# A change to a kernel

A Trainium2 kernel in raw Bass. Each change is traced through the code before it is run; then its result is given, and at the end why.

## The inputs

The reference program's inputs, by name, type and shape:

~~~text
L0_attn_Z_in: float32 [4, 256, 256]
L0_attn_A_l: float32 [32, 32]
L0_attn_r_l: float32 [1]
L0_attn_B_l: float32 [32, 32]
L0_attn_C_l: float32 [32, 32]
L0_ffn_rn_pre1: float32 [256]
L0_ffn_rn_pre2: float32 [256]
L0_ffn_rn_post1: float32 [256]
L0_ffn_rn_post2: float32 [256]
L0_ffn_rn_post: float32 [256]
L0_ffn_w_gate: float32 [256, 1024]
L0_ffn_w_up: float32 [256, 1024]
L0_ffn_w_down: float32 [1024, 256]
L0_ffn_router_w: float32 [256, 8]
L0_ffn_router_scale: float32 [256]
L0_ffn_per_expert_scale: float32 [8]
L0_ffn_we_gate: float32 [8, 256, 128]
L0_ffn_we_up: float32 [8, 256, 128]
L0_ffn_we_down: float32 [8, 128, 256]
L1_attn_w_dkv: float32 [128, 256]
L1_attn_w_q: float32 [256, 256]
L1_attn_w_uk: float32 [256, 128]
L1_attn_w_uv: float32 [256, 128]
L1_attn_w_o: float32 [256, 256]
L1_ffn_wg: float32 [256, 8]
L1_ffn_w1: float32 [8, 128, 256]
L1_ffn_w2: float32 [8, 256, 128]
~~~

## The kernel

This version passes the check below. Parts that the changes do not touch are left out, as marked.

~~~python
from collections import namedtuple
from contextlib import ExitStack
import concourse.bass as bass
from concourse import mybir
F32 = mybir.dt.float32
F32R = mybir.dt.float32r
U32 = mybir.dt.uint32
ALU = mybir.AluOpType
ACT = mybir.ActivationFunctionType
AX = mybir.AxisListType
P = 128
D = 256
# ... lines 13 to 15 left out
BLK = BT * P
KC = D // P
E = 8
J0 = 8
U0 = J0 + E
U1 = E
# ... lines 22 to 25 left out
HEADS = 16
HD = D // HEADS
SLOT = 32
SEQ = 256
LAG = 2
STAGES = ["ffn0", "attn0", "ffn0", "ffn1", "attn1", "ffn1"]
NORMS = [(0, 0), (0, 1), (1, 0), (2, 0), (1, 1), (2, 1), (3, 0), (3, 1), (4, 0), (4, 1), (5, 0), (5, 1)]
# ... lines 33 to 36 left out
PAIRS = HEADS // 2
PAIR = 2 * HD
K_ROWS = 3 * PAIR
ONE_COL = K_ROWS + 4
GROUP = 4
TURN = 6
SUM = 12
OUT_STEPS = (27, 29, 32, 34, 36, 38)
V_STEPS = (25, 41)
# ... lines 46 to 54 stand in the diff
N_SETUP = 6
def program(nc, x_in, w0, w1, wr, pre, posts, att0, r0, ident_in, cap_in, iota_in, wa, rows_in, zeros_in, bias_in, split_out, out,
            stages=STAGES):
    with ExitStack() as ctx:
        def sb(name, shape, dt=F32):
            return ctx.enter_context(nc.sbuf_tensor(name, shape, dt))
        def sem(name):
            return ctx.enter_context(nc.semaphore(name))
        ps = ctx.enter_context(nc.psum_tensor("ps", [P, 8, 512], F32))
        x = sb("x", [P, TILES, D])
        z2 = sb("z", [P, 2, BT, D])
        zh = sb("zh", [P, KC, BLK], F32R)
        zl = sb("zl", [P, KC, BLK], F32R)
# ... lines 68 to 80 left out
        gel = sb("gel", [P, 2, BLK])
        act32 = sb("act32", [P, 2, BLK])
        ah = sb("ah", [P, NA, BLK], F32R)
        al = sb("al", [P, NA, BLK], F32R)
# ... lines 85 to 98 left out
        small = sb("small", [SA, BLK])
# ... lines 100 to 128 left out
        wa_h = sb("wa_h", [P, WA], F32R)
        wa_l = sb("wa_l", [P, WA], F32R)
        bias = sb("bias", [P, 3 * P])
        ch = sb("ch", [P, BLK], F32R)
        cl = sb("cl", [P, BLK], F32R)
        qh = sb("qh", [P, 2, BLK], F32R)
        ql = sb("ql", [P, 2, BLK], F32R)
# ... lines 136 to 148 stand in the diff
                    for a, q in ((ah, qh), (al, ql))]
        mark = sb("mark", [P, 1])
        nmin = sb("nmin", [P, 2, 4, 2])
        rec = sb("rec", [P, 2, HEADS])
        x_in_s = [sem(f"x_loaded{b}") for b in range(3)]
        ident_s = sem("ident_loaded")
        pre_s = sem("pre_weights_loaded")
        const_s = sem("consts_loaded")
        stage_s = [sem(f"stage_loaded{i}") for i in range(NST)]
        out_s = sem("out_stored")
        x_half_s = sem("x_first_tiles_done")
# ... lines 160 to 201 left out
        x_s = [sem(f"x_done{b}") for b in range(2)]
# ... lines 203 to 206 left out
        mt_s = sem("attn0_mt")
        px_s = sem("attn0_px")
        sc_ps_s = sem("attn0_scores_in_psum")
        att_s = sem("attn0_relu")
        attz_s = sem("attn0_corner")
        xz_s = sem("attn0_xz")
        o0_s = sem("attn0_out_in_psum")
# ... lines 214 to 225 stand in the diff
        wah_s = sem("attn1_weights_hi")
        wal_s = sem("attn1_weights_lo")
        q_ps = sem("q_in_psum")
        qh_s = sem("q_hi")
        ql_s = sem("q_lo")
        c_ps = sem("ckv_in_psum")
        ch_s = sem("ckv_hi")
# ... lines 233 to 235 left out
        kl_s = sem("k_lo")
# ... lines 237 to 245 left out
        t_ps = sem("scores_t_in_psum")
# ... lines 247 to 259 left out
        plan, blocks = [], {"ffn0": 0, "ffn1": 0, "attn1": 0}
        chain = [(s, kind) for s, kind in enumerate(stages) if kind != "attn0"]
        for i, (s, kind) in enumerate(chain):
            p = NORMS.index((s, 0))
            plan.append(Stage(s, kind, p, NORMS.index((s, 1)) - p, blocks[kind],
                              chain[i - 1][1] if i else None, chain[i + 1][1] if i + 1 < len(chain) else None,
                              blocks["ffn0"], blocks["ffn1"]))
            blocks[kind] += 2
        f0, norms = blocks["ffn0"], len(NORMS)
        routed = {}
        for st in plan:
            if st.kind.startswith("ffn"):
                for b in range(2):
                    routed[st.kind, st.k + b] = len(routed)
# ... lines 274 to 281 left out
        def units(st, b, kind):
            return {"ffn0": U0, "ffn1": U1}[kind] * ({"ffn0": st.d0, "ffn1": st.d1}[kind] + b * (st.kind == kind))
        def before(st, b):
            return st.kind if b else st.before
        attn1_p = [st.p for st in plan if st.kind == "attn1"][0]
        blocks_before_attn1 = [st.d1 for st in plan if st.kind == "attn1"][0] if "attn1" in stages else 0
        def prepare_at(st, b):
            return 5 if b == 0 else 4
        last_ffn0 = max(st.s for st in plan if st.kind == "ffn0")
# ... lines 291 to 302 left out
        def head(hd):
            return hd // 2 % SLOTS, hd % 2
        def pair_scores(gp):
            bank = ps[:, gp % 2, :]
            return bank[:, 0:SEQ], bank[:, SEQ:2 * SEQ], ps[:, MISC_BANK, 0:SEQ]
        def turned_bank(hd):
            return 3 + hd % 2
# ... lines 310 to 312 left out
        def _(sp):
            def load_x(b):
                parts = 1 if b else 2
                for i in range(parts):
                    lo, hi = BT * b + BT * i // parts, BT * b + BT * (i + 1) // parts
                    sp.dma_start(x[:, lo:hi, :], x_in[P * lo:P * hi, :].rearrange("(t p) d -> p t d", p=P))\
                      .then_inc(x_in_s[2 * i + b], 16)
            def store(lo, hi):
                sp.dma_start(out[P * lo:P * hi, :].rearrange("(t p) d -> p t d", p=P), x[:, lo:hi, :]).then_inc(out_s, 16)
            def write(b, m, kind):
                hi, lo, hi_s, lo_s = ((qh, ql, qh_s, ql_s), (kh, kl, kh_s, kl_s))[kind]
                sp.wait_ge(hi_s, 2 * b + m + 1)
                sp.wait_ge(lo_s, 2 * b + m + 1)
                for i, src in enumerate((hi, lo)):
# ... lines 327 to 340 stand in the diff
                for part, hl in enumerate((0, 0, 1)):
# ... lines 342 to 348 stand in the diff
                    sp.wait_ge(w_lo, u - NST + 1)
                src, n = (w0[u], 3 * D) if u < U0 else (w1[u - U0], 2 * D)
                sp.dma_start(stage[:, u % NST, 0:n], src).then_inc(stage_s[u % NST], 16)
                if u == NST - 1:
                    load_x(1)
            if "attn1" in stages:
                for b in range(2):
# ... lines 356 to 366 stand in the diff
                for m, kind in ((0, 0), (0, 1), (1, 0), (1, 1)):
                    write(1, m, kind)
                for h in range(4, 8):
                    read(h)
            sp.wait_ge(x_s[0], len(stages))
            store(0, BT)
            sp.wait_ge(x_half_s, 1)
            store(BT, BT + 2)
            sp.wait_ge(x_s[1], len(stages))
            store(BT + 2, TILES)
            sp.wait_ge(out_s, 48)
        @block.gpsimd
        def _(pool):
# ... lines 380 to 384 left out
            def ln_scale(p):
                if p >= norms:
                    return
                kind = stages[NORMS[p][0]]
                if kind == "ffn0":
# ... lines 390 to 411 left out
                nc.gpsimd.tensor_tensor(rinv[:, i, :], ssq_e[:, i, :], half[:, :], ALU.pow).then_inc(ready, 1)
            def moe_rms(fb):
                rms(1, msq_s, rm_s, fb, 1.0 / D, RMS_EPS)
            def sum_rms(fb):
                rms(2, csq_s, rc_s, fb, 4.0 / D, 4.0 * RMS_EPS)
            def hidden_lo(st, b):
                for c in range(U1):
                    n = U1 * (st.k + b) + c
                    slot = (U0 * f0 + n) % NA
                    pool.wait_ge(ah1_s, n + 1)
                    if n >= NA:
                        pool.wait_ge(down1_s, n - NA + 1)
                    nc.gpsimd.tensor_tensor(al[:, slot, :], act32[:, n % 2, :], ah[:, slot, :].bitcast(F32),
                                            ALU.subtract).then_inc(al1_s, 1)
                    if before(st, b) == "ffn0" and c == 1:
                        moe_rms(f0 - 1)
                    if before(st, b) == "ffn0" and c == 4:
                        sum_rms(f0 - 1)
                    if c == prepare_at(st, b):
                        ln_scale(norm(st, b) + 1)
                    if st.k + b == 1 and c >= U1 - WL and "attn1" in stages:
                        i = c - (U1 - WL)
                        cols = slice(i * WA // WL, (i + 1) * WA // WL)
                        if i == 0:
                            pool.wait_ge(wah_s, 1)
                        nc.gpsimd.tensor_tensor(wa_l[:, cols], wa_raw[:, cols], wa_h[:, cols].bitcast(F32),
                                                ALU.subtract).then_inc(wal_s, 1)
            def mask(hd):
                pool.wait_ge(exp_s, hd + 1)
# ... lines 441 to 453 stand in the diff
                    if st.kind == "ffn1":
                        hidden_lo(st, b)
                    elif st.kind == "ffn0":
                        fb = st.k + b
                        if fb:
                            moe_rms(fb - 1)
                            sum_rms(fb - 1)
                        ln_scale(fb * 2 if fb else 1)
                        rms(0, dsq_s, rd_s, fb, 1.0 / D, RMS_EPS)
                        if hosted(fb) is not None:
# ... lines 464 to 474 stand in the diff
                if st.kind == "ffn1" and st.k == 0 and "attn1" in stages:
                    pool.wait_ge(wal_s, WL)
                    nc.gpsimd.memset(va[:, :, :, :], 0.0).then_inc(wal_s, 1)
                    pool.wait_ge(wal_s, WL + 1)
                    nc.gpsimd.memset(va[:, :, :, HD:HD + 1], 1.0).then_inc(wal_s, 1)
                    nc.gpsimd.memset(shift[:, :, :, :], 0.0).then_inc(shz_s, 1)
# ... lines 481 to 483 left out
        def _(pe):
# ... lines 485 to 488 left out
            def transposes(p):
                pe.wait_ge(z_s, p + 1)
                if p == attn1_p + 1:
                    for done in (qh_s, ql_s):
                        pe.wait_ge(done, 2)
                    for done in (kh_s, kl_s):
                        pe.wait_ge(done, 1)
                if p == 0:
                    pe.wait_ge(ident_s, 16)
                for kc in range(KC):
                    for t in range(BT):
                        mm = pe.transpose(ps[:, kc, t * P:(t + 1) * P], z2[:, NORMS[p][1], t, kc * P:(kc + 1) * P],
                                          ident[:, :])
                    mm.then_inc(zt_s, 1)
# ... lines 503 to 521 left out
            def block_start(st, b):
# ... lines 523 to 526 left out
                if before(st, b) != "attn1":
# ... lines 528 to 574 left out
            def down0(n):
# ... lines 576 to 580 left out
                if c == J0 and fb == 0 and "attn0" in stages:
                    pe.wait_ge(a0_set, 3)
                if c == J0:
                    pe.wait_ge(tk, TK * routed["ffn0", fb] + 1)
                    if hosted(fb) is not None:
                        pe.wait_ge(x_s[hosted(fb)], 2)
# ... lines 587 to 597 left out
            def ffn1(st):
                k = st.k
                for b in range(2):
                    for c in range(U1):
                        n, fb = U1 * (k + b) + c, k + b
                        last_out = before(st, b) == "attn1"
# ... lines 604 to 633 left out
            def down1(n):
                c, slot = n % U1, (U0 * f0 + n) % NA
# ... lines 636 to 638 left out
                if "attn1" in stages and n == U1 * 2:
                    pe.wait_ge(yt_s, 8)
                for t in range(BT):
                    mm = split3(ps[:, 6 - 2 * (n % 2) + t // 2, (t % 2) * D:(t % 2 + 1) * D],
                                ah[:, slot, t * P:(t + 1) * P], al[:, slot, t * P:(t + 1) * P],
                                w1_h[:, c, D:], w1_l[:, c, D:], True, True)
                mm.then_inc(down1_s, 1)
            def attn1(st):
                p = st.p
                block_start(st, 0)
                pe.wait_ge(wal_s, WL)
# ... lines 650 to 662 stand in the diff
                project_k(1, 0)
                project_q(1, 1)
                project_k(1, 1)
                for s in range(4 * HEADS + SUM):
                    if s < 4 * HEADS:
                        scores(s)
                    if s % GROUP == 1 and GROUP < s < 4 * HEADS + GROUP:
                        shift_turn(s // GROUP - 1)
                    if TURN <= s < 4 * HEADS + TURN:
                        scores_t(s - TURN)
# ... lines 673 to 688 left out
            def project_q(b, m):
                if b and m == 0:
                    pe.wait_ge(v_s, 2)
                for kc in range(KC):
                    w = W_Q + kc * D + m * P
                    mm = split3(ps[:, q_bank(b, m), :], wa_h[:, w:w + P], wa_l[:, w:w + P], zh[:, kc, :], zl[:, kc, :],
                                kc == 0, kc == KC - 1)
                mm.then_inc(q_ps, 1)
# ... lines 697 to 722 left out
                for i in range(2):
                    t = 2 * (n % 2) + i
                    mm = split3(ps[:, v_bank(n), i * D:(i + 1) * D], ch[:, t * P:(t + 1) * P],
                                cl[:, t * P:(t + 1) * P], wa_h[:, W_V:W_V + D], wa_l[:, W_V:W_V + D], True, True)
                mm.then_inc(v_ps, 1)
            def scores(hd):
                gp, e = divmod(hd, 2)
# ... lines 730 to 740 stand in the diff
                elif gp:
                    pe.wait_ge(sm_s, 2 * gp)
                pe.matmul(second[e], qs[0:K_ROWS, slot, P:SEQ], k_both[:, e, :], start=True, stop=True).then_inc(s_ps, 1)
            def shift_turn(g):
                if g == 0:
                    pe.wait_ge(shz_s, 2)
                    pe.wait_ge(ch_s, 2)
                    pe.wait_ge(cl_s, 2)
                    pe.wait_ge(acc_s, E * f0 + U1 * blocks_before_attn1)
                pe.wait_ge(shl_s, g + 1)
                if g:
                    pe.wait_ge(sht_s, g)
                for i in range(4):
                    mm = pe.transpose(ps[:, 2, i * P:(i + 1) * P], shift[:, g % 2, i, :], ident[:, :])
                mm.then_inc(sht_ps, 1)
            def scores_t(hd):
# ... lines 757 to 763 stand in the diff
                    pe.wait_ge(kh_s, 4)
                    pe.wait_ge(kl_s, 4)
                pe.wait_ge(sht_s, hd // GROUP + 1)
                if hd >= 2:
                    pe.wait_ge(exp_s, hd - 1)
                pe.matmul(ps[:, bank, 0:P], ks[:, slot, e, P:SEQ], qs[:, slot, P:SEQ],
                          start=True, stop=True)
                pe.matmul(ps[:, bank, P:3 * P], ks[:, slot, e, 0:P], qs[:, slot, :],
                          start=True, stop=True).then_inc(t_ps, 1)
            def pv(g, c):
# ... lines 774 to 780 left out
                for j in range(4):
                    o = ps[SLOT * j:SLOT * (j + 1), PV_BANK, g % 2 * SEQ + c * P:(g % 2 + 1) * SEQ]
                    mm = pe.matmul(o, va[:, 2 * (n % 2) + c, 4 * gi + j, :],
                                   pbt[:, g % 2, j, P * (1 - c):P * (3 - 2 * c)], start=c == 0, stop=c == 1,
# ... lines 785 to 847 left out
            for st in plan:
                {"ffn0": ffn0, "ffn1": ffn1, "attn1": attn1}[st.kind](st)
            last = st._replace(before=st.kind, d0=f0, d1=blocks["ffn1"])
            left_downs(last, 0)
        @block.scalar
        def _(act):
            def weights_hi(u):
                act.wait_ge(stage_s[u % NST], 16 * (u // NST + 1))
                raw = stage[:, u % NST, :]
                if u < U0:
                    if u == 0:
                        act.wait_ge(pre_s, 16)
                    for kc in range(KC):
                        nc.scalar.activation(w0u_h[:, u, kc, :, :], raw[:, kc * D:(kc + 1) * D], ACT.Copy,
                                             scale=pre_c[:, int(u >= J0), kc:kc + 1])
                    nc.scalar.activation(w0d_h[:, u, :], raw[:, 2 * D:3 * D], ACT.Copy).then_inc(w_hi, 1)
                else:
                    nc.scalar.activation(w1_h[:, u - U0, :], raw[:, 0:2 * D], ACT.Copy).then_inc(w_hi, 1)
            def normalise(p):
                b = NORMS[p][1]
                act.wait_ge(shift_z_s, p - BY_ACT + 1)
                act.wait_ge(zt_s, KC * zt_count(last_norm(p)))
                for t in range(BT):
                    a = nc.scalar.activation(z2[:, b, t, :], x[:, BT * b + t, :], ACT.Identity, bias=shift_z[:, t:t + 1],
                                             scale=zs[:, t:t + 1])
                a.then_inc(z_s, 1)
            def z_hi(p):
                for kc in range(KC):
                    act.wait_ge(zt_s, KC * (zt_count(p) - 1) + kc + 1)
                    nc.scalar.activation(zh[:, kc, :], ps[:, kc, :], ACT.Copy).then_inc(zh_s, 1)
            def squares(i, src, wait, before, done):
# ... lines 879 to 881 left out
                for t in range(BT):
                    a = nc.scalar.activation(sq[:, t, :], src(t), ACT.Square, accum_out=ssq[:, i, t:t + 1])
                a.then_inc(done, 1)
            def logits_t_out(n, bank):
                act.wait_ge(lgt_ps_s, n + 1)
                nc.scalar.activation(lgt, ps[0:E, bank, :], ACT.Copy).then_inc(lgt_s, 1)
# ... lines 888 to 895 left out
            def act_hi(n):
# ... lines 897 to 899 left out
                nc.scalar.activation(ah[:, n % NA, :], act32[:, n % 2, :], ACT.Copy).then_inc(ah_s, 1)
# ... lines 901 to 907 left out
            def ffn0(st):
                p, k = st.p, st.k
                for b in range(2):
                    for c in range(U0):
                        n, fb = U0 * (k + b) + c, k + b
                        if c == 0:
                            left_hi(st, b)
                            z_hi(norm(st, b))
# ... lines 916 to 927 left out
                        if fb == 3 and c < U1:
# ... lines 929 to 943 left out
            def ffn1(st):
                p, k = st.p, st.k
                for b in range(2):
                    for c in range(U1):
                        n, fb = U1 * (k + b) + c, k + b
                        if c == 0:
                            left_hi(st, b)
                            if before(st, b) != "attn1":
                                z_hi(p + b)
                            if before(st, b) == "attn1":
# ... lines 954 to 963 left out
                        if c == 0 and before(st, b) == "attn1":
# ... lines 965 to 969 left out
                        if before(st, b) == "ffn0" and c == 1:
                            moe_squares(f0 - 1)
                        if before(st, b) == "ffn0" and c == 4:
                            sum_squares(f0 - 1)
                        if c == prepare_at(st, b) + 1 and p + b + 1 < norms:
                            normalise(p + b + 1)
# ... lines 976 to 987 stand in the diff
                    act.wait_ge(written_s[0][m], 32)
                nc.scalar.activation(qh[:, m, :], ps[:, q_bank(b, m), :], ACT.Copy, scale=-(HD ** -0.5)).then_inc(qh_s, 1)
            def c_hi(b):
                act.wait_ge(c_ps, b + 1)
                nc.scalar.activation(ch[:, :], ps[:, c_bank(b), :], ACT.Copy).then_inc(ch_s, 1)
            def k_hi(b, m):
# ... lines 994 to 996 left out
                nc.scalar.activation(kh[:, m, :], ps[:, k_bank(b, m), :], ACT.Copy).then_inc(kh_s, 1)
            def v_out(n):
# ... lines 999 to 1001 left out
                    act.wait_ge(pv_ps, 4 * (n - 1))
                t = 2 * (n % 2)
                nc.scalar.activation(va[:, t:t + 2, :, 0:HD], ps[:, v_bank(n), :].rearrange("p (t h d) -> p t h d", t=2, d=HD),
                                     ACT.Copy).then_inc(v_s, 1)
            def attn1(st):
                p = st.p
# ... lines 1008 to 1036 stand in the diff
                        out_t((s - SUM) // GROUP)
                    for n in range(3):
                        for t in range(2):
                            if s - HEADS * n == OUT_STEPS[3 * t + 1] + 1:
                                out_hi(n, t)
                    if s - 1 in V_STEPS:
                        v_out(2 + V_STEPS.index(s - 1))
                    if s == Z_STEP + 1 and st.after:
                        z_hi(p + 2)
# ... lines 1046 to 1059 stand in the diff
                if g >= SLOTS // 2:
                    act.wait_ge(t_ps, GROUP * (g - SLOTS // 2 + 1))
                nc.scalar.activation(qs[K_ROWS:P, slot:slot + 2, :],
                                     ps[K_ROWS:P, 2, :].rearrange("p (a q) -> p a q", a=2), ACT.Copy).then_inc(sht_s, 1)
            def probs(hd):
                act.wait_ge(t_ps, hd + 1)
                if hd >= 8:
                    act.wait_ge(pv_ps, hd // GROUP - 1)
                nc.scalar.activation(pbt[:, hd // GROUP % 2, hd % GROUP, :], ps[:, turned_bank(hd), 0:3 * P], ACT.Exp,
                                     scale=-1.0).then_inc(exp_s, 1)
            def out_t(g):
# ... lines 1071 to 1073 left out
                nc.scalar.activation(ot[g // 4 % 2][:, g % 4, :], ps[:, PV_BANK, g % 2 * SEQ:(g % 2 + 1) * SEQ], ACT.Copy).then_inc(ot_s, 1)
            def out_hi(n, t):
                act.wait_ge(o2_ps, 2 * n + t + 1)
                nc.scalar.activation(oth[n][:, t, :, :].rearrange("p c q -> p (c q)"), ps[:, out_bank(n, t), 0:D], ACT.Copy)\
                  .then_inc(oth_s, 1)
            def attn0_mt(a, i):
                act.wait_ge(mt_ps_s, 2 * a + i + 1)
                nc.scalar.activation(mt[:, i, :, :], ps[:, 7, :], ACT.Copy).then_inc(mt_s, 1)
# ... lines 1082 to 1084 left out
            act.dma_start(pre_c[:, :, :], pre).then_inc(pre_s, 16)
            act.dma_start(ident[:, :], ident_in).then_inc(ident_s, 16)
            act.dma_start(wr_raw[:, :, :, :], wr).then_inc(const_s, 16)
            act.dma_start(a0[:, :], att0).then_inc(const_s, 16)
            act.dma_start(r0c[:, :], r0.partition_broadcast(P)).then_inc(const_s, 16)
            act.dma_start(cap_c[:, :], cap_in).then_inc(const_s, 16)
            act.dma_start(iota_b[:, :], iota_in.partition_broadcast(P)).then_inc(const_s, 16)
            act.dma_start(post_b[:, :], posts.partition_broadcast(P)).then_inc(const_s, 16)
            if "ffn0" in stages:
                weights_hi(0)
            for st in plan:
                {"ffn0": ffn0, "ffn1": ffn1, "attn1": attn1}[st.kind](st)
        @block.vector
        def _(dve):
# ... lines 1099 to 1127 left out
            def ln_stats(p):
# ... lines 1129 to 1131 left out
                else:
                    dve.wait_ge(x_s[b], s)
# ... lines 1134 to 1144 left out
            def normalise(p):
                b = NORMS[p][1]
                dve.wait_ge(zs_s, p + 1)
                if p >= 2:
                    last = last_norm(p)
                    if stages[NORMS[last][0]] == "attn0":
                        dve.wait_ge(sc_ps_s, 2 * b + 2)
                        dve.wait_ge(xz_s, b + 1)
                    else:
                        dve.wait_ge(zt_s, KC * zt_count(last))
                for t in range(BT):
                    i = V.tensor_scalar(z2[:, b, t, :], x[:, BT * b + t, :], mv[:, t, 0:1], zs[:, t:t + 1],
                                        ALU.subtract, ALU.mult)
                i.then_inc(z_s, 1)
# ... lines 1159 to 1170 left out
            def shift_logits(n, top):
# ... lines 1172 to 1176 left out
                V.tensor_tensor(lsh[:, :, :], lg[:, :, :], mx[:, :, 0:1].broadcast_to([P, BT, E]),
# ... lines 1178 to 1184 left out
                for r in range(top):
                    i = V.tensor_tensor(eq[:, :, :, r], iota_b[:, :].rearrange("p (t e) -> p t e", t=BT),
                                        mif[:, :, r:r + 1].broadcast_to([P, BT, E]), ALU.is_equal)
# ... lines 1188 to 1190 left out
            def expert_weights(n, kind, slot):
# ... lines 1192 to 1199 left out
                tstep(V.tensor_tensor(gs[:, :, :], em[:, :, :], erec[:, :].rearrange("p (t o) -> p t o", o=1)
                                      .broadcast_to([P, BT, E]), ALU.mult))
                tdone()
                if kind == "ffn0":
                    pes = post_b[:, 3 * D:3 * D + E].rearrange("p (o e) -> p o e", o=1).broadcast_to([P, BT, E])
                    tstep(V.tensor_tensor(aff[:, slot, :, :], gs[:, :, :], pes, ALU.mult))
                else:
# ... lines 1207 to 1211 left out
                    tstep(V.scalar_tensor_tensor(aff[:, slot, :, :], gs1[:, :, :], 0.5, selm[:, :, :], ALU.mult, ALU.mult))
                assert steps["tk"] == TK * (n + 1)
            def accumulate(sums, ready, count, total, e, base, slot, n_tk):
# ... lines 1215 to 1219 left out
                for t in range(BT):
                    o = ps[:, base + t // 2, (t % 2) * D:(t % 2 + 1) * D]
                    a = aff[:, slot, t, e:e + 1]
# ... lines 1223 to 1257 left out
            def moe_norm(fb):
                dve.wait_ge(rm_s, fb + 1)
                dve.wait_ge(dn_s, fb + 1)
                if fb:
                    dve.wait_ge(x_s[(fb - 1) % 2], x_count(fb - 1))
# ... lines 1263 to 1268 left out
            def finish0(fb, b):
# ... lines 1270 to 1277 left out
                V.tensor_tensor(xb, xb, tmp[:, :, :], ALU.add).then_inc(x_s[b], 1)
            def x_count(fb):
                return [st.s for st in plan if st.kind == "ffn0" and st.k == fb // 2 * 2][0] + 1
# ... lines 1281 to 1289 left out
            def prepare(p, part):
                if p < norms and not (part and p >= BY_ACT):
                    (normalise if part else ln_stats)(p)
            def ffn0(st):
                p, k = st.p, st.k
                for b in range(2):
                    for c in range(U0):
# ... lines 1297 to 1313 left out
                        if fb == 0 and c == 3 and "attn0" in stages:
                            attn0_setup()
                        if fb == 3 and c < U1:
# ... lines 1317 to 1324 left out
                        if a is None:
# ... lines 1326 to 1334 left out
                            if c in ((6, 7), (7, 9))[b]:
                                prepare(norm(st, b) + 1, ((6, 7), (7, 9))[b].index(c))
                        else:
# ... lines 1338 to 1341 left out
                            if c == 4:
                                take_logits(routed["ffn0", fb], 6)
                                prepare(2 * fb, 0)
                            if c == 5:
                                prepare(2 * fb, 1)
# ... lines 1347 to 1354 left out
                            if c in (11, 12):
                                prepare(2 * fb + 1, c - 11)
                        if c == J0 + 2:
                            dense_norm(fb)
            def ffn1(st):
                p, k = st.p, st.k
                for b in range(2):
                    for c in range(U1):
                        n, fb = U1 * (k + b) + c, k + b
                        after_ffn0, after_attn1 = (before(st, b) == kind for kind in ("ffn0", "attn1"))
# ... lines 1365 to 1390 left out
                        if c == first or c == first + 1:
                            prepare(p + b + 1, c - first)
                if st.after is None:
                    for i in (3, 2, 1):
                        acc1(U1 * (k + 2) - i)
            def stage_of(fb):
                return [st.s for st in plan if st.kind == "ffn1" and st.k == fb // 2 * 2][0]
            def acc1(n):
                fb, e = divmod(n, U1)
                b, base, total = fb % 2, 6 - 2 * (n % 2), E * f0 + n
                dve.wait_ge(down1_s, n + 1)
                if e == 0:
                    dve.wait_ge(tk, TK * (routed["ffn1", fb] + 1))
                    dve.wait_ge(x_s[b], stage_of(fb))
                if total:
                    dve.wait_ge(acc_s, total)
                for t in range(BT):
# ... lines 1408 to 1410 left out
                    if t == 1 and n == U1 * blocks["ffn1"] - 1:
                        i.then_inc(x_half_s, 1)
                i.then_inc(acc_s, 1)
                if e == E - 1:
                    dve.wait_ge(acc_s, total + 1)
                    V.memset(mark[:, :], 0.0).then_inc(x_s[b], 1)
            def q_lo(b, m):
                dve.wait_ge(qh_s, 2 * b + m + 1)
                if b:
                    dve.wait_ge(written_s[0][m], 32)
                V.scalar_tensor_tensor(ql[:, m, :], ps[:, q_bank(b, m), :], -(HD ** -0.5), qh[:, m, :].bitcast(F32),
                                       ALU.mult, ALU.subtract).then_inc(ql_s, 1)
# ... lines 1423 to 1425 left out
            def k_lo(b, m):
                dve.wait_ge(kh_s, 2 * b + m + 1)
                if b:
                    dve.wait_ge(written_s[1][m], 32)
                V.tensor_tensor(kl[:, m, :], ps[:, k_bank(b, m), :], kh[:, m, :].bitcast(F32), ALU.subtract)\
                 .then_inc(kl_s, 1)
            def attn1(st):
                p = st.p
                left_acc(st, 0, 3)
# ... lines 1435 to 1455 stand in the diff
                    for n in range(3):
                        for t in range(2):
                            if s - HEADS * n == OUT_STEPS[3 * t] + 1:
                                out_norm(n, t)
                            if s - HEADS * n == OUT_STEPS[3 * t + 1] + 2:
                                out_lo(n, t)
                            if s - HEADS * n == OUT_STEPS[3 * t + 2] + 1:
                                out_add(p, n, t)
                    if s in LN_STEPS:
                        prepare(p + 2, LN_STEPS.index(s))
# ... lines 1466 to 1472 left out
            def bias_min(hd):
                dve.wait_ge(s_ps, hd + 1)
                if hd == 0:
                    dve.wait_ge(sel_in_s, 32)
                both, *second = pair_scores(hd // 2)
                e, row = hd % 2, hd % GROUP // 2 * 2
                parts = [(second[e], slice(P, 3 * P), row + 1, e)]
                if e == 0:
                    parts = [(both[:, P * j:P * (j + 1)], slice(0, P), row, j) for j in range(2)] + parts
                for s, cols, c, j in parts:
                    i = V.tensor_tensor_reduce(s, s, bias[:, cols], 1.0, FAR, ALU.add, ALU.min,
                                               nmin[:, hd // GROUP % 2, c, j:j + 1])
                i.then_inc(sm_s, 1)
            def shifts(g):
                cols = shift[:, g % 2, :, :]
                return nmin[:, g % 2, :, :], cols[:, :, K_ROWS:K_ROWS + 2], cols[:, :, K_ROWS + 2:K_ROWS + 4]
# ... lines 1489 to 1500 left out
            def out_norm(n, t):
# ... lines 1502 to 1506 left out
                V.reciprocal(rec[:, t, :], o[:, :, HD]).then_inc(rec_s, 1)
                dve.wait_ge(rec_s, c)
                V.tensor_tensor(on[:, t, :].rearrange("p (h d) -> p h d", d=HD), o[:, :, 0:HD],
                                rec[:, t, :].rearrange("p (h o) -> p h o", o=1).broadcast_to([P, HEADS, HD]),
# ... lines 1511 to 1516 left out
            def out_add(p, n, t):
# ... lines 1518 to 1521 left out
                if t == 1 and n % 2:
                    dve.wait_ge(yt_s, c)
                    V.memset(mark[:, :], 0.0).then_inc(x_s[n // 2], 1)
# ... lines 1525 to 1543 left out
            def attn0_add(a, i):
# ... lines 1545 to 1547 left out
                V.tensor_tensor(xb, xb, ps[:, 6 + i, :].rearrange("p (t d) -> p t d", t=2), ALU.add)                 .then_inc(x_s[a] if i else upd_s, 1)
            prepare(0, 0)
            prepare(0, 1)
            for st in plan:
                if st.kind == "ffn0" and st.k == 0:
                    weights_lo(0)
                {"ffn0": ffn0, "ffn1": ffn1, "attn1": attn1}[st.kind](st)
def kernel(**inputs):
    import numpy as np
    import concourse.bacc as bacc
    from concourse.bass_utils import run_bass_kernel_spmd
    a = {k: np.asarray(v) for k, v in inputs.items()}
    f = {k[7:]: v for k, v in a.items() if k.startswith("L0_ffn_")}
    dense = [f[n].reshape(KC, P, J0, P) for n in ("w_gate", "w_up")]
    dense = np.stack(dense).transpose(3, 2, 1, 0, 4)
    moe = [f[n].reshape(E, KC, P, P) for n in ("we_gate", "we_up")]
    moe = np.stack(moe).transpose(1, 3, 2, 0, 4)
    down = np.concatenate([f["w_down"].reshape(J0, P, D), f["we_down"]])
    w0 = np.concatenate([np.concatenate([dense, moe]).reshape(U0, P, 2 * D), down], axis=2)
    w1u = a["L1_ffn_w1"].reshape(E, P, KC, P).transpose(0, 3, 2, 1).reshape(E, P, D)
    w1 = np.concatenate([w1u, a["L1_ffn_w2"].transpose(0, 2, 1)], axis=2)
    wr = np.stack([f["router_w"].reshape(KC, P, E), a["L1_ffn_wg"].reshape(KC, P, E)]).transpose(2, 0, 1, 3)
    pre = np.stack([f[n].reshape(KC, P) for n in ("rn_pre1", "rn_pre2", "router_scale")]).transpose(2, 0, 1)
    posts = np.concatenate([f["rn_post1"], f["rn_post2"], f["rn_post"], f["per_expert_scale"]])
    att0 = np.concatenate([a["L0_attn_A_l"].T, a["L0_attn_B_l"], a["L0_attn_C_l"]], axis=1)
    cap = np.full((P, 1), 3.4028235e38, np.float32)
    cap[P - 1] = 0.0
    t = {n: a["L1_attn_" + n].T for n in ("w_q", "w_dkv", "w_uk", "w_uv", "w_o")}
    chunks = {n: v.reshape(-1, P, v.shape[1]).transpose(1, 0, 2).reshape(P, -1) for n, v in t.items()}
    wa = np.concatenate([chunks[n] for n in ("w_q", "w_dkv", "w_uk", "w_uv", "w_o")], axis=1)
    rows = np.zeros((P - K_ROWS, 2, SEQ), np.float32)
# ... lines 1579 to 1585 stand in the diff
    arrays = {
        "x": a["L0_attn_Z_in"].reshape(TOKENS, D), "w0": w0, "w1": w1, "wr": wr, "pre": pre, "posts": posts,
        "att0": att0, "r0": a["L0_attn_r_l"], "ident": np.eye(P, dtype=np.float32), "cap": cap,
        "iota": np.tile(np.arange(E, dtype=np.float32), BT), "wa": wa,
        "rows": rows.reshape(P - K_ROWS, 2 * SEQ), "zeros": zeros, "bias": bias,
    }
    arrays = {k: np.ascontiguousarray(v) for k, v in arrays.items()}
    nc = bacc.Bacc("TRN2", target_bir_lowering=False, num_devices=1)
    args = [nc.dram_tensor(f"in_{k}_dram", v.shape, mybir.dt.from_np(v.dtype), kind="ExternalInput").ap()
            for k, v in arrays.items()]
    out = nc.dram_tensor("out_dram", (TOKENS, D), F32, kind="ExternalOutput").ap()
    split_out = nc.dram_tensor("split_out", (2, 2, 2, D, BLK), F32, kind="Internal").ap()
    program(nc, *args, split_out, out)
    got = run_bass_kernel_spmd(nc, [{f"in_{k}_dram": v for k, v in arrays.items()}], core_ids=[0])
    return got.results[0]["out_dram"].reshape(4, SEQ, D)
~~~

## The check

Each version is built for the chip and then run in the instruction-level simulator with its race detector on. The run must end, and the outputs must be finite and agree with the reference within bounds. A version can fail by a data race, a semaphore race, a deadlock, NaN or inf, wrong values, a read of memory that it has not written, or a refusal by the build. The simulator fills memory that was never written with NaN and refuses most reads of bytes that still belong to an earlier tile. The race detector takes semaphore waits and drains, with what follows from them, as order. Queue order serves between TensorE's matmuls and transposes, except in the row-tile case below; on another engine it does not order a compute instruction's write after an earlier compute instruction's read, whatever the distance. It also counts as data races, when nothing orders them, two engines on one PSUM bank and 32-partition quadrant, reads included; two matmuls from different row tiles of one tiling mode into one bank and quadrant; and two Pool instructions in which different Q7 cores both read or both write the same 16 partitions, the cores being counted from each operand's start partition. A wait on an engine's compute instruction covers its earlier compute instructions. Most reads of SBUF or PSUM bytes last written under another tensor's name are refused, padding included.

## Change 1, to the kernel above

~~~diff
--- before.py
+++ after.py
@@ -46,9 +46,9 @@
 LN_STEPS = (57, 61)
 Z_STEP = 66
 HALF = PAIRS // 2
-SLOTS = 8
-AHEAD = 6
+SLOTS = 16
 STACKED = 16 * 9
+HALVES = SLOTS // HALF
 Stage = namedtuple("Stage", "s kind p gap k before after d0 d1")
 FAR = 3.0e38
 NA = 3
@@ -136,13 +136,10 @@
         kh, kl = ah, al
         qs = sb("qs", [P, SLOTS, SEQ], F32R)
         ks = sb("ks", [P, SLOTS, 2, SEQ], F32R)
-        q_raw = sb("q_raw", [P, 2, HALF, SEQ])
-        k_raw = sb("k_raw", [P, 2, HALF, 2, SEQ])
         va = sb("va", [P, BT, HEADS, SLOT])
         pbt = sb("pbt", [P, 2, 4, 3 * P])
         shift = macc[:, :, :].rearrange("p t d -> p (t d)").rearrange("p (s c m) -> p s c m", s=2, c=4)
         wa_raw = va[:, :, :, :].rearrange("p t h s -> p (t h s)")[:, 0:WA]
-        rows_raw = pbt[:, :, :, :].rearrange("p g j q -> p (g j q)")[K_ROWS:P, 0:2 * SEQ]
         ot = [b[:, :, :].rearrange("p s (g q) -> p (s g) q", q=SEQ) for b in (gel, act32)]
         on = comb[:, 0:2, :]
         oth, otl = [[t[:, i, :].rearrange("p (t c q) -> p t c q", t=2, c=KC) for t, i in ((a, 2), (a, 2), (a, 2), (q, 0))]
@@ -214,12 +211,9 @@
         upd_s = sem("attn0_updated")
         wa_s = sem("attn1_weights_loaded")
         sel_in_s = sem("attn1_consts_loaded")
-        zero_s = sem("k_raw_zeroed")
+        zero_s = sem("k_stacks_zeroed")
         written_s = [[sem(f"{kind}_written{m}") for m in range(2)] for kind in "qk"]
-        stack_s = [sem(f"stacks_loaded{m}") for m in range(2)]
-        pair_s = sem("k_pair_ready")
-        q_pair_s = sem("q_pair_ready")
-        rows_s = sem("k_rows_ready")
+        stack_s = [sem(f"stacks_loaded{i}") for i in range(HALVES)]
         zth_ps = sem("half_zt_ready")
         zhh_s = sem("half_zh_ready")
         zlh_s = sem("half_zl_ready")
@@ -327,14 +321,14 @@
                     sp.dma_start(split_out[kind, i, b, P * m:P * (m + 1), :], src[:, m, :].bitcast(F32))\
                       .then_inc(written_s[kind][m], 16)
             def read(h):
-                n, m, i = h // 2, h % 2, h % 2
+                n, m, i = h // 2, h % 2, h % HALVES
                 b, cols, rows = n // 2, slice(n % 2 * SEQ, (n % 2 + 1) * SEQ), slice(P * m, P * (m + 1))
-                if h >= 2:
-                    sp.wait_ge(pair_s, HALF * (h - 1))
-                    sp.wait_ge(q_pair_s, HALF * (h - 1))
+                slots = slice(HALF * i, HALF * (i + 1))
+                if h >= HALVES:
+                    sp.wait_ge(t_ps, 2 * HALF * (h - HALVES + 1))
                 sp.wait_ge(written_s[0][m], 32 * (b + 1))
                 for part, hl in enumerate((0, 1, 0)):
-                    sp.dma_start(q_raw[PAIR * part:PAIR * (part + 1), i, :, :],
+                    sp.dma_start(qs[PAIR * part:PAIR * (part + 1), slots, :].bitcast(F32),
                                  split_out[0, hl, b, rows, cols].rearrange("(a r) q -> r a q", r=PAIR))\
                       .then_inc(stack_s[i], 16)
                 sp.wait_ge(written_s[1][m], 32 * (b + 1))
@@ -342,7 +336,7 @@
                     src = split_out[1, hl, b, rows, cols].rearrange("(a e r) q -> e r a q", e=2, r=HD)
                     for e in range(2):
                         r = PAIR * part + HD * e
-                        sp.dma_start(k_raw[r:r + HD, i, :, e, :], src[e]).then_inc(stack_s[i], 16)
+                        sp.dma_start(ks[r:r + HD, slots, e, :].bitcast(F32), src[e]).then_inc(stack_s[i], 16)
             load_x(0)
             for u in range(U0 + U1):
                 if u >= NST:
@@ -356,11 +350,8 @@
                     sp.wait_ge(x_s[b], last_ffn0 + 1)
                 sp.dma_start(wa_raw, wa).then_inc(wa_s, 16)
                 sp.dma_start(bias[:, :], bias_in).then_inc(sel_in_s, 16)
-                sp.dma_start(rows_raw, rows_in).then_inc(sel_in_s, 16)
-                sp.dma_start(k_raw[0:K_ROWS, :, :, :, :].rearrange("p i a e q -> p (i a e q)"),
-                             zeros_in.partition_broadcast(K_ROWS)).then_inc(zero_s, 16)
                 sp.wait_ge(zero_s, 16)
-                for m, kind in ((0, 0), (0, 1), (1, 1), (1, 0)):
+                for m, kind in ((0, 0), (1, 0), (0, 1), (1, 1)):
                     write(0, m, kind)
                 for h in range(4):
                     read(h)
@@ -441,13 +432,6 @@
                 both = pbt[:, hd // 4 % 2, hd % 4, 0:2 * P].rearrange("p (c q) -> p c q", c=2)
                 nc.gpsimd.affine_select(both, both, pattern=[[0, 2], [1, P]], compare_op=ALU.is_ge, fill=0.0, base=0,
                                         channel_multiplier=-1).then_inc(cap_s, 1)
-            def round_pair(gp):
-                h, slot = gp // HALF, gp % SLOTS
-                if gp % HALF == 0:
-                    pool.wait_ge(stack_s[h % 2], STACKED * (h // 2 + 1))
-                if gp >= SLOTS:
-                    pool.wait_ge(t_ps, 2 * (gp - SLOTS) + 2)
-                nc.gpsimd.tensor_copy(ks[0:K_ROWS, slot, :, :], k_raw[0:K_ROWS, h % 2, gp % HALF, :, :]).then_inc(pair_s, 1)
             ln_scale(0)
             for st in plan:
                 for b in range(2):
@@ -464,11 +448,7 @@
                             ln_scale(fb * 2 + 1)
                     elif b == 0:
                         ln_scale(st.p + 1)
-                        for gp in range(AHEAD):
-                            round_pair(gp)
                         for hd in range(4 * HEADS):
-                            if hd % 2 == 0 and hd // 2 + AHEAD < 4 * PAIRS:
-                                round_pair(hd // 2 + AHEAD)
                             if hd == LN_STEPS[0] - TURN + 1:
                                 ln_scale(st.p + 2)
                             mask(hd)
@@ -650,13 +630,13 @@
                 split_ready(p)
                 project_c(0)
                 project_q(0, 0)
+                project_q(0, 1)
                 project_k(0, 0)
                 pe.wait_ge(acc_s, E * f0 + U1 * st.d1 - 1)
                 project_k(0, 1)
-                project_q(0, 1)
+                transposes(p + 1)
                 project_v(0)
                 project_v(1)
-                transposes(p + 1)
                 split_ready(p + 1)
                 project_c(1)
                 project_q(1, 0)
@@ -730,11 +710,12 @@
                 slot, k_both = gp % SLOTS, ks[0:K_ROWS, gp % SLOTS, :, :]
                 both, *second = pair_scores(gp)
                 if e == 0:
-                    pe.wait_ge(pair_s, gp + 1)
-                    pe.wait_ge(q_pair_s, gp + 1)
+                    if gp % HALF == 0:
+                        h = gp // HALF
+                        pe.wait_ge(stack_s[h % HALVES], STACKED * (h // HALVES + 1))
                     if gp == 0:
                         for done in (kh_s, kl_s):
-                            pe.wait_ge(done, 4)
+                            pe.wait_ge(done, 3)
                     if gp >= 2:
                         pe.wait_ge(sm_s, 2 * gp - 3)
                     pe.matmul(both, qs[0:K_ROWS, slot, 0:P], k_both[:, :, 0:P], start=True, stop=True)
@@ -757,7 +738,7 @@
                 slot, e = head(hd)
                 bank = turned_bank(hd)
                 if hd == 0:
-                    pe.wait_ge(rows_s, 2)
+                    pe.wait_ge(sel_in_s, 32)
                     pe.wait_ge(qh_s, 3)
                     pe.wait_ge(ql_s, 3)
                 if hd == 1:
@@ -976,12 +957,6 @@
                         if fb == 1 and c == 2 and "attn1" in stages:
                             act.wait_ge(wa_s, 16)
                             nc.scalar.activation(wa_h[:, :], wa_raw, ACT.Copy).then_inc(wah_s, 1)
-                        if fb == 1 and c in (4, 5) and "attn1" in stages:
-                            act.wait_ge(sel_in_s, 32)
-                            slots = slice((c - 4) * SLOTS // 2, (c - 3) * SLOTS // 2)
-                            nc.scalar.activation(ks[K_ROWS:P, slots, :, :].rearrange("p s e q -> p s (e q)"),
-                                                 rows_raw.rearrange("p (o q) -> p o q", o=1)
-                                                 .broadcast_to([P - K_ROWS, SLOTS // 2, 2 * SEQ]), ACT.Copy).then_inc(rows_s, 1)
             def q_hi(b, m):
                 act.wait_ge(q_ps, 2 * b + m + 1)
                 if b:
@@ -1008,29 +983,23 @@
                 z_hi(p)
                 c_hi(0)
                 q_hi(0, 0)
+                q_hi(0, 1)
                 k_hi(0, 0)
                 k_hi(0, 1)
-                q_hi(0, 1)
+                normalise(p + 1)
+                z_hi(p + 1)
                 v_out(0)
                 v_out(1)
-                normalise(p + 1)
-                z_hi(p + 1)
                 c_hi(1)
-                for gp in range(HALF):
-                    round_q(gp)
                 q_hi(1, 0)
                 k_hi(1, 0)
                 q_hi(1, 1)
                 k_hi(1, 1)
-                for gp in range(HALF, AHEAD):
-                    round_q(gp)
                 for s in range(4 * HEADS + SUM):
                     if s % GROUP == 1 and GROUP < s < 4 * HEADS + GROUP:
                         shift_out(s // GROUP - 1)
                     if TURN <= s < 4 * HEADS + TURN:
                         probs(s - TURN)
-                        if s % 2 == 0 and (s - TURN) // 2 + AHEAD < 4 * PAIRS:
-                            round_q((s - TURN) // 2 + AHEAD)
                     if s == LN_STEPS[1]:
                         normalise(p + 2)
                     if s % GROUP == 1 and s > SUM:
@@ -1046,14 +1015,6 @@
                 if st.after != "ffn1":
                     out_hi(3, 0)
                     out_hi(3, 1)
-            def round_q(gp):
-                h, slot = gp // HALF, gp % SLOTS
-                if gp % HALF == 0:
-                    act.wait_ge(stack_s[h % 2], STACKED * (h // 2 + 1))
-                if gp >= SLOTS:
-                    act.wait_ge(t_ps, 2 * (gp - SLOTS) + 2)
-                nc.scalar.activation(qs[0:K_ROWS, slot, :], q_raw[0:K_ROWS, h % 2, gp % HALF, :], ACT.Copy)\
-                  .then_inc(q_pair_s, 1)
             def shift_out(g):
                 slot, _ = head(GROUP * g)
                 act.wait_ge(sht_ps, g + 1)
@@ -1435,21 +1396,23 @@
                 z_lo(p)
                 left_acc(st, 0, 2)
                 left_acc(st, 0, 1)
+                prepare(p + 1, 0)
                 c_lo(0)
                 q_lo(0, 0)
+                q_lo(0, 1)
                 k_lo(0, 0)
                 k_lo(0, 1)
-                prepare(p + 1, 0)
-                q_lo(0, 1)
                 z_lo(p + 1)
                 c_lo(1)
                 q_lo(1, 0)
                 k_lo(1, 0)
-                q_lo(1, 1)
-                k_lo(1, 1)
                 for s in range(4 * HEADS + SUM):
                     if s < 4 * HEADS:
                         bias_min(s)
+                    if s == 0:
+                        q_lo(1, 1)
+                    if s == 3:
+                        k_lo(1, 1)
                     if s % GROUP == GROUP - 1 and s < 4 * HEADS:
                         shift_hi(s // GROUP)
                         shift_lo(s // GROUP)
@@ -1579,7 +1542,7 @@
     for e in range(2):
         rows[e, e] = rows[2 + e, e] = -1.0
     rows[ONE_COL - K_ROWS] = -0.0625 * np.arange(SEQ)
-    zeros = np.zeros(PAIRS * BLK, np.float32)
+    zeros = np.zeros(2 * PAIRS * BLK, np.float32)
     q, j = np.arange(SEQ)[:, None], np.arange(SEQ)[None, :]
     far = np.where(j <= q, -0.0625 * j, FAR).astype(np.float32)
     bias = np.concatenate([far[:P, :P], far[P:, :]], axis=1)
~~~

### Trace

1. The hunks in order.
 - Constants: `SLOTS` goes from 8 to 16, `AHEAD` goes, and `HALVES` = 16 // 4 = 4 is new.
 - Buffers: `q_raw`, `k_raw` and the view `rows_raw` go. `qs` and `ks` grow with `SLOTS`.
 - Semaphores: `zero_s` is renamed, `stack_s` has 4 members, and `pair_s`, `q_pair_s`, `rows_s` go.
 - SP `read`: the DMAs now land in `qs` and `ks` through `.bitcast(F32)`, with a wait on `t_ps`.
 - SP attn1 part: the rows DMA and the zero-fill DMA go, and the order of `write(0, ...)` changes.
 - Pool: `round_pair` and its calls go.
 - PE: `project_q(0, 1)` and `transposes(p + 1)` move earlier. `scores` waits on `stack_s`, and `kh_s`/`kl_s` at 3. `scores_t(0)` waits on `sel_in_s` 32.
 - ACT: the constant-row copy into `ks` goes, `round_q` goes, and the order changes.
 - DVE: `prepare(p + 1, 0)` moves earlier, and `q_lo(1, 1)` and `k_lo(1, 1)` move into the head loop.
 - Host: `zeros` has 2 * 8 * 512 = 8192 elements.

2. Space. Before, per partition: `qs` 8·256·4 = 8192 bytes, `ks` 16384, `q_raw` 2·4·256·4 = 8192, `k_raw` 16384, in all 49152. After: `qs` 16384 and `ks` 32768, in all 49152. The sum is unchanged, so space closes.

3. Slot indices in `read`. `slots = slice(HALF * i, HALF * (i + 1))` with `i = h % HALVES` gives h=0: 0..3, h=3: 12..15, h=4: 0..3, h=7: 12..15. In `scores`, `gp % SLOTS` for gp=0 is 0, gp=15 is 15, gp=16 is 0, gp=31 is 15. The two agree. Each read issues 3 q DMAs and 3·2 k DMAs, 9·16 = 144 = `STACKED`. PE at gp=16 has h=4 and waits `stack_s[0]` ≥ 144·2, which the second read into that member supplies. The count closes.

4. Reuse of a slot. Could read(4) overwrite slots 0..3 while PE still reads them? It waits `t_ps` ≥ 2·4·(4−4+1) = 8. `t_ps` at 8 means scores_t(7), the last head of pair 3, is complete. scores(7) was issued before it on PE, and the Trainium skill says matmuls complete in program order. At h=7 the wait is 32, heads 24..31, pairs 12..15. This closes. `shift_out(8)` waits `t_ps` ≥ 4·(8−8+1) = 4, which frees pairs 0 and 1, the slots it writes. That closes too.

5. Two DMA streams on one semaphore. `stack_s[0]` carries read(0) and read(4). read(4) is issued after `t_ps` 8, which follows scores(0), which waited for the full 144. The two sets are therefore not in flight together.

6. DRAM path. `write(0, ...)` order is now q0, q1, k0, k1, each waiting on `hi_s` and `lo_s` at m + 1. ACT and DVE produce q (0,0), q (0,1), k (0,0), k (0,1), as PE does. The order is compatible. `read` waits `written_s[..][m]` ≥ 32·(b+1), two DMAs per write, with the b=1 writes placed after read(3). `q_hi(1, m)` waits `written_s[0][m]` at 32 before reuse of `qh`. This closes.

7. The F32R destination. The skill says that a DMA to a float32r destination always casts, and a cast needs GpSimd. `qs[...].bitcast(F32)` keeps both sides F32, so that rule is met. The stored values come from `qh`, `ql`, `kh`, `kl`, already written as F32R. Whether a builder demands that an engine instruction produce an F32R matmul operand is something the Trainium skill does not say. It stays a possible refusal, unsettled by any printed line.

8. The moved DVE work. `bias_min(0)` runs before `q_lo(1, 1)`. It needs scores(0), which waits `kh_s` and `kl_s` at 3, and the third `kl` is `k_lo(1, 0)`, before the loop. `k_lo(1, 1)` comes after `bias_min(3)`. scores_t(0) waits `ql_s` 3; the next head's waits on `kl_s` 4 follow at s=7. scores(3) precedes both on PE, so no circle arises here. The bank functions `q_bank` and `k_bank` are left out, so overlap of those banks with banks 0 and 1 and `MISC_BANK` is not settled.

9. The zero fill. Every `ks` slot needs zeros outside the diagonal, because `read` writes only `ks[r:r + HD, slots, e, :]`: PAIR = 32, HD = 16, so for e=0 rows 0..15 of each 32 and for e=1 rows 16..31. The matmul reads `k_both`, rows 0..95 of both e. Who writes the other half? The old line was the DMA from `zeros_in` with `.then_inc(zero_s, 16)`, into `k_raw`. It is removed and nothing is added. `zeros` was enlarged to 8192 = 16·2·256, exactly one row of `ks`, yet no printed DMA reads it.

10. The wait that stayed. The new SP text reads:
 `sp.dma_start(wa_raw, wa).then_inc(wa_s, 16)`
 `sp.dma_start(bias[:, :], bias_in).then_inc(sel_in_s, 16)`
 `sp.wait_ge(zero_s, 16)`
 Could an unprinted line raise `zero_s`? The hunk line numbers chain without a gap (−20 after the Pool part, −39 at DVE, −37 at the host), so no added line is missing. An unchanged line filling a full `ks` row from `zeros_in` would not fit the old 4096-element array, and the name was served by the removed DMA. No incrementer remains in the print, so `zero_s` stays 0 and SP stops there.

11. What follows the stop. SP never runs `write(0, ...)` or `read(0)`, so `stack_s[0]` stays 0. PE reaches scores(0) at `pe.wait_ge(stack_s[h % HALVES], 144)` and stops, unless it stops earlier: `q_hi(1, 0)` waits `written_s[0][0]` ≥ 32, which also never comes. ACT, DVE and PE all wait, and SP never reaches its stores.

12. The second loss. `sel_in_s` needs 32 in `bias_min(0)` and in `scores_t(0)`. Bias gives 16, and the other 16 came from the removed rows DMA. Rows 96..127 of `ks`, formerly written by the ACT copy, also have no printed writer, and `scores_t` reads all 128 partitions. Without the hang this would be a read of unwritten memory, but the waits on `sel_in_s` stop first.

13. Weighing. The slot and reuse counts hold. The wait on `zero_s` has no increment and the wait on `sel_in_s` 32 has half of one, both on every schedule. The unwritten parts of `ks` lie behind them. A builder rule on F32R producers could come earlier, but nothing printed establishes it. The forecast is a hang at SP's wait on `zero_s`.

Verdict before the run: it deadlocks (chance of passing: 4 in 100).

### Result

The version deadlocked.

~~~text
DeadlockException: Deadlock detected!
simulate(): machine quiescent with 18 timeline(s) still parked — deadlock:
  core 0 I-107: parked on SemWait { wait: SyncWait { sync_type: semaphore, id: 168, ant_name: Some("k_stacks_zeroed"), wait_mode: sem_ge_imm, wait_value: Some(16), wait_reg: None }, receive_overhead_ns: 0 }
  core 0 I-3082: parked on SemWait { wait: SyncWait { sync_type: semaphore, id: 173, ant_name: Some("stacks_loaded0"), wait_mode: sem_ge_imm, wait_value: Some(144), wait_reg: None }, receive_overhead_ns: 12 }
  core 0 I-419: parked on SemWait { wait: SyncWait { sync_type: semaphore, id: 201, ant_name: Some("probs_ready"), wait_mode: sem_ge_imm, wait_value: Some(1), wait_reg: None }, receive_overhead_ns: 35 }
[cut]
~~~

## Trying a fix

Steps 9, 10 and 12 hold this fault: `k_stacks_zeroed` waits for 16 with no incrementer, and `stacks_loaded0` at 144 and `probs_ready` follow in the cut message. Both removed fills must return, aimed at `ks`: zeros in rows 0 to 95, constants in rows 96 to 127.

~~~diff
--- before.py
+++ after.py
@@ -351,4 +351,9 @@
                 sp.dma_start(wa_raw, wa).then_inc(wa_s, 16)
                 sp.dma_start(bias[:, :], bias_in).then_inc(sel_in_s, 16)
+                sp.dma_start(ks[K_ROWS:P, :, :, :].bitcast(F32).rearrange("p s e q -> p s (e q)"),
+                             rows_in.rearrange("p (o q) -> p o q", o=1)
+                             .broadcast_to([P - K_ROWS, SLOTS, 2 * SEQ])).then_inc(sel_in_s, 16)
+                sp.dma_start(ks[0:K_ROWS, :, :, :].bitcast(F32).rearrange("p s e q -> p (s e q)"),
+                             zeros_in.partition_broadcast(K_ROWS)).then_inc(zero_s, 16)
                 sp.wait_ge(zero_s, 16)
                 for m, kind in ((0, 0), (1, 0), (0, 1), (1, 1)):
~~~

`zero_s` reaches 16 and `sel_in_s` 32. The zero row has 16·2·256 = 8192 elements, the size of `zeros`, and SP waits for it before any `read`. The rows DMA touches other partitions, and `scores_t(0)` waits for it. Risks are the broadcast of a DRAM source over 16 slots, and bank overlaps in the left-out `q_bank` and `k_bank` now that `scores(0)` waits for 3. They leave a pass likely. Chance of passing: 77 in 100.

The patched version was refused by the build.

~~~text
DOES NOT COMPILE: [INTERNAL_ERROR] [NCC_INLA001] Unhandled exception with message: === BIR verification failed ===
Reason: Instruction output is consumed by FP32r matmult I-3085 but is not rounded to FP32r
Instruction: I-105
Opcode: DMACopy
Instruction Source: (DMACopy: I-105)Source Kernel "kernel:"File "kernel.py",line 353
Output index: 0
Argument AP:
Access Pattern: [[8192,32],[512,16],[1,512]]
Offset: 786432
Memory Location: {ks}@SB<0,173600>(128x32768)#Internal DebugInfo: <ks||[128, 16, 2, 256]>
[cut]
~~~

### A second try, on top of the first

The first try restored the fills, but its patch fell short: the build now refuses its rows DMA, I-105. The `[8192,32],[512,16],[1,512]` pattern covers 32 partitions, 16 slots and 512 elements of `ks`. The DMA writes through `.bitcast(F32)`, while FP32r matmul I-3085 consumes the tensor and requires rounded output. Change 1 removed the copies in `round_pair`, `round_q` and the constant-row copy that did the rounding. The zero fill and every `read` likely break the same rule, so all are mended. The Trainium skill's page on DMA says a float32r destination casts, and only GpSimd issues a cast. The Pool queue can therefore issue them without the bitcast, which keeps the direct loads and 16 slots. Reads 4 to 7 follow `mask(7)`, `mask(15)`, `mask(23)` and `mask(31)`, when `t_ps` has reached 8, 16, 24 and 32.

~~~diff
--- before.py
+++ after.py
@@ -321,21 +321,4 @@
                     sp.dma_start(split_out[kind, i, b, P * m:P * (m + 1), :], src[:, m, :].bitcast(F32))\
                       .then_inc(written_s[kind][m], 16)
-            def read(h):
-                n, m, i = h // 2, h % 2, h % HALVES
-                b, cols, rows = n // 2, slice(n % 2 * SEQ, (n % 2 + 1) * SEQ), slice(P * m, P * (m + 1))
-                slots = slice(HALF * i, HALF * (i + 1))
-                if h >= HALVES:
-                    sp.wait_ge(t_ps, 2 * HALF * (h - HALVES + 1))
-                sp.wait_ge(written_s[0][m], 32 * (b + 1))
-                for part, hl in enumerate((0, 1, 0)):
-                    sp.dma_start(qs[PAIR * part:PAIR * (part + 1), slots, :].bitcast(F32),
-                                 split_out[0, hl, b, rows, cols].rearrange("(a r) q -> r a q", r=PAIR))\
-                      .then_inc(stack_s[i], 16)
-                sp.wait_ge(written_s[1][m], 32 * (b + 1))
-                for part, hl in enumerate((0, 0, 1)):
-                    src = split_out[1, hl, b, rows, cols].rearrange("(a e r) q -> e r a q", e=2, r=HD)
-                    for e in range(2):
-                        r = PAIR * part + HD * e
-                        sp.dma_start(ks[r:r + HD, slots, e, :].bitcast(F32), src[e]).then_inc(stack_s[i], 16)
             load_x(0)
             for u in range(U0 + U1):
@@ -351,18 +334,8 @@
                 sp.dma_start(wa_raw, wa).then_inc(wa_s, 16)
                 sp.dma_start(bias[:, :], bias_in).then_inc(sel_in_s, 16)
-                sp.dma_start(ks[K_ROWS:P, :, :, :].bitcast(F32).rearrange("p s e q -> p s (e q)"),
-                             rows_in.rearrange("p (o q) -> p o q", o=1)
-                             .broadcast_to([P - K_ROWS, SLOTS, 2 * SEQ])).then_inc(sel_in_s, 16)
-                sp.dma_start(ks[0:K_ROWS, :, :, :].bitcast(F32).rearrange("p s e q -> p (s e q)"),
-                             zeros_in.partition_broadcast(K_ROWS)).then_inc(zero_s, 16)
-                sp.wait_ge(zero_s, 16)
                 for m, kind in ((0, 0), (1, 0), (0, 1), (1, 1)):
                     write(0, m, kind)
-                for h in range(4):
-                    read(h)
                 for m, kind in ((0, 0), (0, 1), (1, 0), (1, 1)):
                     write(1, m, kind)
-                for h in range(4, 8):
-                    read(h)
             sp.wait_ge(x_s[0], len(stages))
             store(0, BT)
@@ -438,4 +411,21 @@
                 nc.gpsimd.affine_select(both, both, pattern=[[0, 2], [1, P]], compare_op=ALU.is_ge, fill=0.0, base=0,
                                         channel_multiplier=-1).then_inc(cap_s, 1)
+            def read(h):
+                n, m, i = h // 2, h % 2, h % HALVES
+                b, cols, rows = n // 2, slice(n % 2 * SEQ, (n % 2 + 1) * SEQ), slice(P * m, P * (m + 1))
+                slots = slice(HALF * i, HALF * (i + 1))
+                if h >= HALVES:
+                    pool.wait_ge(t_ps, 2 * HALF * (h - HALVES + 1))
+                pool.wait_ge(written_s[0][m], 32 * (b + 1))
+                for part, hl in enumerate((0, 1, 0)):
+                    pool.dma_start(qs[PAIR * part:PAIR * (part + 1), slots, :],
+                                   split_out[0, hl, b, rows, cols].rearrange("(a r) q -> r a q", r=PAIR))\
+                        .then_inc(stack_s[i], 16)
+                pool.wait_ge(written_s[1][m], 32 * (b + 1))
+                for part, hl in enumerate((0, 0, 1)):
+                    src = split_out[1, hl, b, rows, cols].rearrange("(a e r) q -> e r a q", e=2, r=HD)
+                    for e in range(2):
+                        r = PAIR * part + HD * e
+                        pool.dma_start(ks[r:r + HD, slots, e, :], src[e]).then_inc(stack_s[i], 16)
             ln_scale(0)
             for st in plan:
@@ -454,8 +444,18 @@
                     elif b == 0:
                         ln_scale(st.p + 1)
+                        pool.dma_start(ks[K_ROWS:P, :, :, :].rearrange("p s e q -> p s (e q)"),
+                                       rows_in.rearrange("p (o q) -> p o q", o=1)
+                                       .broadcast_to([P - K_ROWS, SLOTS, 2 * SEQ])).then_inc(zero_s, 16)
+                        pool.dma_start(ks[0:K_ROWS, :, :, :].rearrange("p s e q -> p (s e q)"),
+                                       zeros_in.partition_broadcast(K_ROWS)).then_inc(zero_s, 16)
+                        pool.wait_ge(zero_s, 32)
+                        for h in range(HALVES):
+                            read(h)
                         for hd in range(4 * HEADS):
                             if hd == LN_STEPS[0] - TURN + 1:
                                 ln_scale(st.p + 2)
                             mask(hd)
+                            if hd % (2 * HALF) == 2 * HALF - 1 and hd // (2 * HALF) < HALVES:
+                                read(HALVES + hd // (2 * HALF))
                 if st.kind == "ffn1" and st.k == 0 and "attn1" in stages:
                     pool.wait_ge(wal_s, WL)
@@ -744,5 +744,5 @@
                 bank = turned_bank(hd)
                 if hd == 0:
-                    pe.wait_ge(sel_in_s, 32)
+                    pe.wait_ge(zero_s, 32)
                     pe.wait_ge(qh_s, 3)
                     pe.wait_ge(ql_s, 3)
@@ -1442,5 +1442,5 @@
                 dve.wait_ge(s_ps, hd + 1)
                 if hd == 0:
-                    dve.wait_ge(sel_in_s, 32)
+                    dve.wait_ge(sel_in_s, 16)
                 both, *second = pair_scores(hd // 2)
                 e, row = hd % 2, hd % GROUP // 2 * 2
~~~

The casting DMAs write `ks` and `qs` as F32R, so each producer rounds. `zero_s` reaches 32 by two DMAs and `sel_in_s` 16 by bias alone. Pool waits for both fills before `read(0)`, and `scores(32)` needs `read(4)`, issued after `mask(7)`, so no circle arises. The build may still not count a DMA cast as rounding, or the Pool queue may refuse a shape. The PSUM banks in left-out lines also remain untested, so the odds are about even. Chance of passing: 55 in 100.

The patched version passed the check.

The run confirms the patched version as a whole, though not on a chip; it cures both faults. "every `read` likely break the same rule" was a guess, and false: the failing version was built with each `read` through `.bitcast(F32)`. Moving the reads to Pool was more than needed. It gives up their separate SP stream: the first `mask` now follows the fills and `read(0)` to `read(3)`, and `read(4)` follows `mask(7)`. The zero fill was never tested alone.

## Why change 1 failed

A wait needs an increment; the code and the message give this rule. In the first kernel the zero-fill DMA into `k_raw` supplied it, and the rows DMA brought `sel_in_s` to 32.

The refusal of the first try gives a second rule: raw input data that an FP32r matmul consumes must be rounded to FP32r. A bitcast changes only the declared type, and the rows came raw from the input. In the first kernel ACT's copy rounded them, and the Pool and ACT copies rounded the stacks. The direct reads met the rule already, since the build accepted them. Their source is `split_out`, which holds what engines wrote into the F32R buffers `qh`, `ql`, `kh` and `kl`; that this origin is what the build counts is not shown.

A chip would hang too on the first fault: the Trainium skill's page on debugging hangs names unsatisfiable semaphore waits as a cause of hangs.

The trace in hindsight. The forecast was right. Step 10 decided it, and I-107 confirms it; I-3082 confirms the PE stop in step 11.

Step 13 is false in one place: "The unwritten parts of `ks` lie behind them", meaning both waits. `scores(0)` reads rows 0..95 after waits on `stack_s`, `kh_s` and `kl_s`. `bias_min(0)` waits on `sel_in_s` after `s_ps`, so with `zero_s` satisfied alone the unwritten halves would be read first (not run). Of the unwritten parts, rows 96..127 lie behind `sel_in_s`; those that `scores(0)` reads do not.

One argument of step 10 is false too: an unchanged line that fills a full `ks` row would have fitted the old `zeros`, since the old row had 8·2·256 = 4096 elements, as many as the old array. The step's conclusion rests on its other grounds.

The doubt of step 7 is settled for this build: it does ask for rounded data. It accepted the reads in the failing version and refused a fill with raw input data. Step 8's bank overlap rested on left-out functions; the patched version keeps that order of PE, ACT and DVE work and passes.

To carry over. When a staging buffer is removed and its data now lands directly in the final buffer, list every semaphore the deleted DMAs and copies incremented and match it against each remaining wait. Then name the new writer of every padding or constant region that the old path filled, and, where a deleted copy rounded the data, ask whether the new writer rounds it or its source was already rounded.
